# A change to a kernel

A Trainium2 kernel in Tile for eight cores. Each change is traced through the code before it is run; then its result is given, and at the end why.

## The inputs

From the reference program:

~~~python
kernel_name = 'mk_flamingo_gated_d1_seqx_r4_e62d9c'
~~~

The reference program's inputs, by name, type and shape, before any split over the cores:

~~~text
x: bfloat16 [32, 128, 256]
ctx_1024: bfloat16 [32, 128, 256]
g_xattn: bfloat16 [1]
g_ffn: bfloat16 [1]
L0_xattn_Wt: bfloat16 [128, 128]
L0_xattn_Wp: bfloat16 [128, 128]
L0_xattn_Wg: bfloat16 [128, 128]
L0_xattn_Wz: bfloat16 [8, 16, 16]
L0_xattn_gamma: bfloat16 [128]
L0_xattn_beta: bfloat16 [128]
L0_ffn_Wq: bfloat16 [512, 256]
L0_ffn_keys: bfloat16 [4, 128, 2, 64]
L0_ffn_down_embed: bfloat16 [4096, 256]
L0_ffn_up_embed: bfloat16 [4096, 256]
L0_ffn_Wg: bfloat16 [1024, 256]
L0_ffn_Wu: bfloat16 [1024, 256]
L0_ffn_Wd: bfloat16 [256, 1024]
~~~

## The kernel

This version passes the check below.

~~~python
import concourse.bass as bass
from concourse import mybir
BF = mybir.dt.bfloat16
F32 = mybir.dt.float32
U32 = mybir.dt.uint32
U16 = mybir.dt.uint16
ALU = mybir.AluOpType
AF = mybir.ActivationFunctionType
AX = mybir.AxisListType
PSUM = bass.MemoryType.PSUM
P = 128
NB = 4
D = 256
NIX = 32
EPS = 1e-5
ORDER = """
S.1.0 H.1 a.0 Y a.0 S.1.1 a.0 a.0 I.1 D.0.0 a.0 H.0 a.0 a.0 M.0.0 z a.1 s.0.0 z I.8 z D.0.1 z a.1 e.0.0 z a.1 D.0.2 z
a.1 s.0.1 z a.1 D.0.3 a.1 s.0.2 a.1 a.1 M.0.1 h s.0.3 a.1 h M.0.2 e.0.1 a.1 h M.0.3 e.0.2 a.1 h M.0.4 a.1 e.0.3 h a.1
h h M.0.5 e.0.4 a.1 M.0.6 n.0 h e.0.5 N.0 a.1 M.0.7 h e.0.6 a.1 h a.1 T.0 S.0.1 h t.0 h a.1 h D.0.4 e.0.7 a.0 H.2 n.1
a.0 a.0 D.0.5 s.0.4 a.0 a.0 N.1 D.0.6 a.0 s.0.5 a.0 a.0 H.3 T.1 a.0 s.0.6 D.0.7 a.0 t.1 a.0 a.0 D.0.8 a.0 s.0.7 E a.0
a.0 a.0 S.3.0 a.0 s.0.8 a.0 a.0 S.3.1 a.0 a.0 i.3.0 a.0 a.1 S.2.0 a.0 q.0 i.3.1 M.1.0 a.1 b.0 Q.0 a.1 M.1.1 b.0 e.1.0
a.1 e.1.1 b.0 b.0 b.0 i.2.0 b.0 b.0 g.1.0.G b.0 a.1 b.0 a.1 M.1.2 b.0 a.1 b.0 a.1 M.1.3 b.0 e.1.2 g.0.0.V g.0.1.G
M.1.4 b.0 e.1.3 M.1.5 b.0 e.1.4 o.0.G M.1.6 e.1.5 M.1.7 e.1.6 D.0.9 e.1.7 D.0.10 s.0.9 a.1 g.1.1.G a.1 a.1 G.0.0 a.2
q.1 a.1 s.0.10 D.0.11 a.2 v.0.0.0 b.1 g.0.2.G D.0.12 g.0.3.V v.0.0.1 b.1 D.0.13 s.0.11 a.2 F.0.m s.0.12 b.1 a.2 a.2
s.0.13 a.2 a.2 a.3 Q.1 D.0.14 a.3 v.0.0.2 b.1 D.0.15 b.1 v.0.0.3 b.1 b.1 b.1 S.2.1 a.3 s.0.14 b.1 a.3 G.0.1 b.1 a.3
i.2.1 b.1 D.1.0 a.3 v.0.1.0 b.1 a.2 b.1 v.0.1.1 s.0.15 b.1 o.1.G v.0.1.2 D.1.1 v.0.1.3 D.1.2 s.1.0 s.1.1 D.1.3 a.2
w.0.1.G s.1.2 a.2 G.1.0 a.2 s.1.3 a.2 a.2 D.1.4 a.2 v.1.0.0 a.2 D.1.5 a.3 v.1.0.1 a.2 a.3 D.1.6 a.2 v.1.0.2 w.0.0.G
a.3 F.0.1 v.1.0.3 a.2 a.3 a.2 a.3 s.1.4 a.2 a.3 G.1.1 s.1.5 a.2 a.2 a.3 s.1.6 D.1.7 a.2 a.3 w.0.3.G a.2 v.1.1.0 a.3
F.0.0 a.2 a.3 v.1.1.1 a.2 a.2 a.3 v.1.1.2 D.1.8 a.2 a.2 a.3 v.1.1.3 a.2 D.1.9 a.3 q.2 b.2 s.1.7 w.1.0.G F.0.3 a.3 b.2
Q.2 s.1.8 a.3 b.2 s.1.9 D.1.10 b.2 b.2 b.2 b.2 D.1.11 b.2 s.1.10 a.3 b.2 w.1.1.G a.3 D.1.12 b.2 a.3 s.1.11 b.2 a.3
D.1.13 b.2 s.1.12 a.3 b.2 D.1.14 s.1.13 b.2 D.1.15 s.1.14 o.2.G F.1.1 s.1.15 F.1.0 a.3 a.3 a.3 q.3 w.0.2.V w.1.2.G
G.2.0 Q.3 a.3 F.0.2 v.2.0.0 g.1.2.V b.3 v.2.0.1 b.3 F.1.m v.2.0.2 w.1.3.G v.2.0.3 f.0.V b.3 b.3 G.2.1 b.3 b.3 b.3 b.3
F.1.2 v.2.1.0 b.3 b.3 b.3 v.2.1.1 g.1.3.G b.3 F.1.3 v.2.1.2 b.3 v.2.1.3 A.0 b.3 L f.1.A w.2.3.G o.3.V F.2.m w.2.2.V
w.2.0.V G.3.0 w.2.1.G F.2.3 d.0.3 v.3.0.0 v.3.0.1 b.3 F.2.2 v.3.0.2 A.1 m.0.1 G.3.1 m.0.0 m.0.2 F.2.1 v.3.1.0 d.1.2
v.3.1.1 m.1.0 F.2.0 d.1.3 m.1.1 f.2.V U.0 A.2 U.1
""".split()
OPEN = min(ORDER.index(e) for e in ORDER if e == "G.0.0" or e.startswith("F.0"))
def input_shard_spec():
    s = (("core_a", "core_b", "hbm"), None, None)
    return {"x": s, "ctx_1024": s}
def kernel(tc, ins, outs):
    nc = tc.nc
    out = outs[0]
    V, S, T, G = nc.vector, nc.scalar, nc.tensor, nc.gpsimd
    RG = [list(range(8))]
    ET = mybir.EngineType
    order = {ET.PE, ET.Activation, ET.DVE, ET.Pool}
    with tc.manual_schedule(engines=order), tc.tile_pool(name="const", bufs=1) as cp, tc.tile_pool(name="work", bufs=2) as wp:
        hp_cm = tc.tile_pool(name="head", bufs=1)
        hp = hp_cm.__enter__()
        xr = ins["x"].rearrange("b c d -> c b d")
        cr = ins["ctx_1024"].rearrange("b c d -> c b d")
        xt = [cp.tile([P, 2, D], BF, name="xt%d" % i) for i in range(2)]
        ct = [cp.tile([P, 2, D], BF, name="ct%d" % i) for i in range(2)]
        wx = cp.tile([P, 3, P], BF, name="wx")
        wz = cp.tile([P, 16], BF, name="wz")
        gam = cp.tile([P, 4], BF, name="gam")
        nc.sync.dma_start(out=xt[0][:], in_=xr[:, 0:2])
        S.dma_start(out=wz[:], in_=ins["L0_xattn_Wz"].rearrange("g o c -> (g o) c"))
        nc.sync.dma_start(out=ct[0][:], in_=cr[:, 0:2])
        S.dma_start(out=wx[:, 0, :], in_=ins["L0_xattn_Wt"][:, :])
        nc.sync.dma_start(out=wx[:, 1, :], in_=ins["L0_xattn_Wp"][:, :])
        S.dma_start(out=wx[:, 2, :], in_=ins["L0_xattn_Wg"][:, :])
        nc.sync.dma_start(out=xt[1][:], in_=xr[:, 2:4])
        nc.sync.dma_start(out=ct[1][:], in_=cr[:, 2:4])
        keysT = cp.tile([P, 512], BF, name="keysT")
        wq = cp.tile([P, 4, D], BF, name="wq")
        for p in range(2):
            nc.sync.dma_start(
                out=wq[p * 64:(p + 1) * 64],
                in_=ins["L0_ffn_Wq"][p * 256:(p + 1) * 256, :].rearrange("(h n) d -> n h d", h=4),
            )
        nc.sync.dma_start_transpose(out=keysT[:], in_=ins["L0_ffn_keys"].rearrange("h k p n -> (h k) (p n)"))
        dnT = [cp.tile([P, 2, 2048], BF, name="dnT%d" % q) for q in range(2)]
        for q in range(2):
            nc.sync.dma_start_transpose(out=dnT[q][:], in_=ins["L0_ffn_down_embed"][q * 2048:(q + 1) * 2048, :])
        wgfT = cp.tile([P, 2, 1024], BF, name="wgfT")
        wufT = cp.tile([P, 2, 1024], BF, name="wufT")
        nc.sync.dma_start_transpose(out=wgfT[:], in_=ins["L0_ffn_Wg"][:, :])
        nc.sync.dma_start_transpose(out=wufT[:], in_=ins["L0_ffn_Wu"][:, :])
        wdT = cp.tile([P, 8, D], BF, name="wdT")
        nc.sync.dma_start_transpose(out=wdT[:], in_=ins["L0_ffn_Wd"][:, :])
        up = cp.tile([P, NIX, D], BF, name="up")
        nc.sync.dma_start(out=up[:], in_=ins["L0_ffn_up_embed"].rearrange("(a p) d -> p a d", p=P))
        mhalf = cp.tile([P, 2], F32, name="mhalf")
        ones = cp.tile([P, P], BF, name="ones")
        one = cp.tile([P, 1], F32, name="one")
        G.memset(one[:], 1.0)
        spun = cp.tile([P, 256], BF, name="spun")
        warm = cp.tile([P, 1], F32, name="warm")
        ident = cp.tile([P, P], BF, name="ident")
        gm = cp.tile([P, 8, 16], BF, name="gm")
        V.memset(spun[:], 0.0)
        V.memset(mhalf[:], -0.5)
        S.activation(warm[:], mhalf[:, 0:1], AF.Silu)
        G.memset(ones[:], 1.0)
        G.affine_select(out=ident[:], in_=ones[:], pattern=[[-1, P]], compare_op=ALU.is_equal, fill=0.0,
                        base=0, channel_multiplier=1)
        G.affine_select(out=gm[:], in_=ones[:].rearrange("p (a b) -> p a b", b=16), pattern=[[-16, 8], [0, 16]],
                        compare_op=ALU.is_ge, fill=0.0, base=0, channel_multiplier=1)
        G.affine_select(out=gm[:], in_=gm[:], pattern=[[16, 8], [0, 16]],
                        compare_op=ALU.is_ge, fill=0.0, base=15, channel_multiplier=-1)
        for c, n in ((2, "g_xattn"), (3, "g_ffn")):
            G.dma_start(out=gam[:, c:c + 1], in_=ins[n].rearrange("(o c) -> o c", o=1).to_broadcast([P, 1]))
        for c, n in ((0, "gamma"), (1, "beta")):
            G.dma_start(out=gam[:, c:c + 1], in_=ins["L0_xattn_" + n].rearrange("(c o) -> c o", o=1))
        gm16 = cp.tile([P, P], F32, name="gm16")
        gth = cp.tile([P, 2], F32, name="gth")
        tgg = cp.tile([P, 2], F32, name="tgg")
        hnc = [cp.tile([P, D], F32, name="hnc%d" % b) for b in range(NB)]
        hnT = [cp.tile([P, 2, 2 * P], BF, name="hnT%d" % i) for i in range(2)]
        AT = cp.tile([P, 2, 1024], BF, name="AT")
        sil = [cp.tile([P, NIX, 2 * P], BF, name="sil%d" % i) for i in range(2)]
        aT = [cp.tile([P, 8, 2 * P], BF, name="aT%d" % i) for i in range(2)]
        mine = [cp.tile([P, D], BF, name="mine%d" % b) for b in range(3)]
        every = [cp.tile([P, 8, D], BF, name="every%d" % b) for b in range(NB)]
        last_m = [cp.tile([P, P], BF, name="last_m%d" % c) for c in range(2)]
        with tc.tile_pool(name="psm", bufs=3, space=PSUM) as pm:
            pw_cm = tc.tile_pool(name="ps1", bufs=1, space=PSUM)
            ps = pw_cm.__enter__()
            wxT = cp.tile([P, 2, P], BF, name="wxT")
            w2T = cp.tile([P, P], BF, name="w2T")
            def fold_pg():
                ptr = pm.tile([P, 2, P], BF, name="mm")
                for i in range(2):
                    T.transpose(ptr[:, i, :], wx[:, 1 + i, :], ident[:])
                S.activation(wxT[:], ptr[:], AF.Copy)
            wzbT = cp.tile([P, P], BF, name="wzbT")
            def fold_z():
                wzbd = cp.tile([P, 8, 16], BF, name="wzbd")
                V.tensor_tensor(out=wzbd[:], in0=gm[:], in1=wz[:].unsqueeze(1).to_broadcast([P, 8, 16]), op=ALU.mult)
                ptr2 = pm.tile([P, P], BF, name="mm")
                T.transpose(ptr2[:], wzbd[:].rearrange("p a b -> p (a b)"), ident[:])
                V.tensor_copy(wzbT[:], ptr2[:])
            def fold_t():
                pw2 = pm.tile([P, P], F32, name="mm")
                T.matmul(pw2[:], lhsT=wx[:, 0, :], rhs=wzbT[:], start=True, stop=True)
                V.tensor_copy(w2T[:], pw2[:])
            class Pair:
                def __init__(self, hf):
                    self.hf, self.x2, self.c2, self.hn = hf, xt[hf], ct[hf], [None, None]
                def new(self, shape, name, dt=F32):
                    t = hp.tile(shape, dt, name="%s_%d" % (name, self.hf))
                    setattr(self, name, t)
                    return t
                def rsqrt(self, name, var):
                    ve = self.new([P, 2], "ve" + name)
                    V.tensor_scalar(ve[:], var, EPS, None, op0=ALU.add)
                    G.tensor_tensor(out=self.new([P, 2], name)[:], in0=ve[:], in1=mhalf[:], op=ALU.pow)
                def x_stats(self):
                    st, mv = self.new([P, 2, 6], "st"), self.new([P, 2, 2], "mv")
                    for i in range(2):
                        V.bn_stats(st[:, i, :], self.x2[:, i, :])
                    for i in range(2):
                        V.bn_aggr(mv[:, i, :], st[:, i, :])
                    self.rsqrt("rs", mv[:, :, 1])
                def x_shift(self):
                    V.scalar_tensor_tensor(out=self.new([P, 2], "nb")[:], in0=self.mv[:, :, 0], scalar=-1.0, in1=self.rs[:],
                                           op0=ALU.mult, op1=ALU.mult)
                def x_norm(self, i):
                    if i == 0:
                        self.new([P, 2, D], "xn", BF)
                    S.activation(self.xn[:, i, :], self.x2[:, i, :], AF.Identity, bias=self.nb[:, i:i + 1], scale=self.rs[:, i:i + 1])
                def p_mm(self):
                    self.pp = ps.tile([P, 2, D], F32, name="pp")
                    T.matmul(self.pp[:], lhsT=wxT[:, 0, :], rhs=self.xn[:], start=True, stop=True)
                def g_mm0(self):
                    self.pg = ps.tile([P, 2, D], F32, name="pg")
                    T.matmul(self.pg[:], lhsT=wxT[:, 1, :], rhs=self.c2[:], start=True, stop=True)
                def g_mm1(self):
                    S.activation(self.new([P, 2, D], "gsb")[:], self.pg[:], AF.Copy)
                def y_mm(self):
                    self.py = ps.tile([P, 2, D], F32, name="py%d" % self.hf)
                    T.matmul(self.py[:], lhsT=w2T[:], rhs=self.c2[:], start=True, stop=True)
                def zt_(self):
                    zt = self.new([P, 2, D], "z")
                    S.activation(zt[:], self.c2[:], AF.Copy, scale=gth[:, 0:1])
                def z_(self):
                    G.tensor_tensor(out=self.z[:], in0=self.z[:], in1=self.x2[:], op=ALU.add)
                def y_stats(self):
                    self.new([P, 2, 3], "sp"), self.new([P, 2, 6], "sty"), self.new([P, 2, 2], "mvy")
                    for i in range(2):
                        V.bn_stats(self.sty[:, i, :], self.py[:, i, :])
                def att(self, i):
                    sp, mvy = self.sp, self.mvy
                    V.bn_aggr(mvy[:, i, :], self.sty[:, i, :])
                    jk = wp.tile([P, D], BF, name="jk")
                    V.scalar_tensor_tensor(out=jk[:], in0=self.pp[:, i, :], scalar=2.0, in1=self.gsb[:, i, :],
                                           op0=ALU.mult, op1=ALU.mult, accum_out=sp[:, i, 0:1])
                    V.tensor_copy(sp[:, i, 1:2], mvy[:, i, 0:1])
                    V.scalar_tensor_tensor(out=sp[:, i, 2:3], in0=mvy[:, i, 0:1], scalar=mvy[:, i, 0:1], in1=mvy[:, i, 1:2],
                                           op0=ALU.mult, op1=ALU.add)
                def sums(self):
                    self.pgs = pm.tile([P, 2, 3], F32, name="mm")
                    T.matmul(self.pgs[:], lhsT=gm16[:], rhs=self.sp[:], start=True, stop=True)
                def a_var(self):
                    g, t1, t2 = self.pgs, self.new([P, 2], "t1"), self.new([P, 2], "t2")
                    gs = self.new([P, 2, 3], "gs")
                    V.tensor_copy(gs[:], g[:])
                    yield
                    V.tensor_tensor(out=t1[:], in0=gs[:, :, 1], in1=gs[:, :, 1], op=ALU.mult)
                    yield
                    V.tensor_tensor(out=t2[:], in0=gs[:, :, 0], in1=gs[:, :, 0], op=ALU.mult)
                    yield
                    V.tensor_tensor(out=t1[:], in0=gs[:, :, 2], in1=t1[:], op=ALU.subtract)
                    yield
                    V.tensor_tensor(out=t2[:], in0=t1[:], in1=t2[:], op=ALU.mult)
                    yield
                    ve = self.new([P, 2], "verv")
                    V.tensor_scalar(ve[:], t2[:], EPS, None, op0=ALU.add)
                    yield
                    G.tensor_tensor(out=self.new([P, 2], "rv")[:], in0=ve[:], in1=mhalf[:], op=ALU.pow)
                    yield
                def h_(self):
                    sc, cb = self.new([P, 2], "sc"), self.new([P, 2], "cb")
                    sth, mvh = self.new([P, 2, 6], "sth"), self.new([P, 2, 2], "mvh")
                    ve, self.rs2, self.nb2 = self.new([P, 2], "veh"), self.new([P, 2], "rs2"), self.new([P, 2], "nb2")
                    V.scalar_tensor_tensor(out=sc[:], in0=self.gs[:, :, 0], scalar=tgg[:, 0:1], in1=self.rv[:], op0=ALU.mult, op1=ALU.mult)
                    yield
                    for i in range(2):
                        b = 2 * self.hf + i
                        V.scalar_tensor_tensor(out=hnc[b][:], in0=self.py[:, i, :], scalar=sc[:, i:i + 1], in1=self.z[:, i, :],
                                               op0=ALU.mult, op1=ALU.add)
                        yield
                        V.bn_stats(sth[:, i, :], hnc[b][:])
                        yield
                        V.bn_aggr(mvh[:, i, :], sth[:, i, :])
                        yield
                        V.tensor_scalar(ve[:, i:i + 1], mvh[:, i, 1:2], EPS, None, op0=ALU.add)
                        yield
                        G.tensor_tensor(out=self.rs2[:, i:i + 1], in0=ve[:, i:i + 1], in1=mhalf[:, :1], op=ALU.pow)
                        yield
                    V.tensor_tensor(out=cb[:], in0=sc[:], in1=self.gs[:, :, 1], op=ALU.mult)
                    yield
                    V.tensor_scalar(cb[:], cb[:], -1.0, tgg[:, 1:2], op0=ALU.mult, op1=ALU.add)
                    yield
                def h_nb(self, i):
                    V.scalar_tensor_tensor(out=self.nb2[:, i:i + 1], in0=self.mvh[:, i, 0:1], scalar=-1.0, in1=self.rs2[:, i:i + 1],
                                           op0=ALU.mult, op1=ALU.mult)
                def h_norm(self, i, E):
                    x = hnc[2 * self.hf + i]
                    self.hn[i] = hn = wp.tile([P, D], BF, name="hn%d" % i)
                    if E is S:
                        S.activation(hn[:], x[:], AF.Identity, bias=self.nb2[:, i:i + 1], scale=self.rs2[:, i:i + 1])
                    else:
                        E.tensor_scalar(hn[:], x[:], self.rs2[:, i:i + 1], self.nb2[:, i:i + 1], op0=ALU.mult, op1=ALU.add)
                def h_tr(self, i):
                    self.hn[i], hn = pm.tile([P, 2, P], BF, name="mm"), self.hn[i]
                    for k in range(2):
                        T.transpose(self.hn[i][:, k, :], hn[:, k * P:(k + 1) * P], ident[:])
                def h_out(self, i):
                    return S.activation(hnT[self.hf][:, :, i * P:(i + 1) * P], self.hn[i][:], AF.Copy)
                def h_shift(self, i):
                    x = hnc[2 * self.hf + i]
                    G.tensor_scalar(x[:], x[:], self.cb[:, i:i + 1], None, op0=ALU.add)
            def fold_keys():
                for p in range(2):
                    for dc in range(2):
                        pa = pm.tile([P, 512], F32, name="mm")
                        for h in range(4):
                            T.matmul(pa[:, h * P:(h + 1) * P], lhsT=wq[p * 64:(p + 1) * 64, h, dc * P:(dc + 1) * P],
                                     rhs=keysT[p * 64:(p + 1) * 64, h * P:(h + 1) * P], start=True, stop=True)
                        S.activation(AT[:, dc, p * 512:(p + 1) * 512], pa[:], AF.Copy)
                        yield
            sims, acc, psim = {}, {}, {}
            def score(b, hf):
                if b >= 2 and b not in sims:
                    sim = cp.tile([P, 8, P], F32, name="sim%d" % b)
                    sims[b] = [sim[:, 0:4, :], sim[:, 4:8, :]]
                pS = ps.tile([P, 512], F32, name=(("pg", "pp"), ("py0", "junk"))[b][hf]) if b < 2 else pm.tile([P, 512], F32, name="mm")
                psim[b, hf, "mm"] = [T.matmul(pS[:], lhsT=hnT[b // 2][:, k, (b % 2) * P:(b % 2 + 1) * P],
                                              rhs=AT[:, k, hf * 512:(hf + 1) * 512], start=(k == 0), stop=(k == 1)) for k in range(2)]
                if b < 2:
                    sims.setdefault(b, [None, None])[hf] = pS[:].rearrange("p (h k) -> p h k", k=P)
                psim[b, hf] = pS
            def score_out(b, hf):
                S.activation(sims[b][hf], psim[b, hf][:], AF.Copy)
            def down(pr, u):
                acc["D", pr, u] = pw = pm.tile([P, 2, 256], F32, name="mm")
                for i in range(2):
                    ix = 2 * u + i
                    for k in range(2):
                        T.matmul(pw[:, i], lhsT=dnT[ix // 16][:, k, (ix % 16) * P:(ix % 16 + 1) * P], rhs=hnT[pr][:, k, :],
                                 start=(k == 0), stop=(k == 1))
            def down_out(pr, u):
                S.activation(sil[pr][:, 2 * u:2 * u + 2, :], acc.pop(("D", pr, u))[:], AF.Silu)
            def mlp(pr, n):
                acc["M", pr, n] = pw = pm.tile([P, 2, 256], F32, name="mm")
                for i in range(2):
                    c = n // 2 * 2 + i
                    for k in range(2):
                        T.matmul(pw[:, i], lhsT=(wgfT, wufT)[n % 2][:, k, c * P:(c + 1) * P], rhs=hnT[pr][:, k, :],
                                 start=(k == 0), stop=(k == 1))
            def mlp_out(pr, n):
                gated[pr, n] = e = wp.tile([P, 2, 256], BF, name=("sg", "su")[n % 2], bufs=5)
                S.activation(e[:], acc.pop(("M", pr, n))[:], (AF.Silu, AF.Copy)[n % 2])
            gated = {}
            def gate(pr, u, E):
                E.tensor_tensor(out=aT[pr][:, 2 * u:2 * u + 2, :], in0=gated.pop((pr, 2 * u))[:], in1=gated.pop((pr, 2 * u + 1))[:], op=ALU.mult)
            iota = cp.tile([P, P], BF, name="iota")
            iota8 = cp.tile([P, 8, 8, 8], BF, name="iota8")
            st_ = {}
            def pick_a(b):
                sim = sims[b]
                m8 = wp.tile([P, 8, 8], F32, name="m8")
                mi = wp.tile([P, 8, 8], U32, name="mi")
                for i in range(9):
                    if i < 8:
                        V.max(out=m8[:, i, :], in_=sim[i // 4][:, i % 4, :])
                        yield
                    if i > 0:
                        V.max_index(out=mi[:, i - 1, :], in_max=m8[:, i - 1, :], in_values=sim[(i - 1) // 4][:, (i - 1) % 4, :])
                        yield
                cand = wp.tile([P, 4, 8, 8], F32, name="cand")
                V.tensor_tensor(out=cand[:], in0=m8[:, 0:4, :].unsqueeze(3).to_broadcast([P, 4, 8, 8]),
                                in1=m8[:, 4:8, :].unsqueeze(2).to_broadcast([P, 4, 8, 8]), op=ALU.add)
                yield
                mib = wp.tile([P, 8, 8], BF, name="mib")
                V.tensor_copy(mib[:], mi[:])
                yield
                s8 = wp.tile([P, 4, 8], F32, name="s8")
                pk = wp.tile([P, 4, 8], U16, name="pk")
                for h in range(5):
                    if h < 4:
                        V.max(out=s8[:, h, :], in_=cand[:, h].rearrange("p a b -> p (a b)"))
                        yield
                    if h > 0:
                        V.max_index(out=pk[:, h - 1, :], in_max=s8[:, h - 1, :], in_values=cand[:, h - 1].rearrange("p a b -> p (a b)"))
                        yield
                dd = wp.tile([P, 4, 8], F32, name="dd")
                st_[b] = {"dd": dd, "mib": mib}
                V.tensor_tensor(out=dd[:], in0=s8[:], in1=s8[:, :, 0:1].to_broadcast([P, 4, 8]), op=ALU.subtract)
                yield
                ab = wp.tile([P, 2, 32, 2], U16, name="ab")
                pk2 = pk[:].rearrange("p h k -> p (h k)").unsqueeze(2).to_broadcast([P, 32, 2])
                V.tensor_scalar(ab[:, 0], pk2, 3, None, op0=ALU.logical_shift_right)
                yield
                V.tensor_scalar(ab[:, 1], pk2, 7, None, op0=ALU.bitwise_and)
                yield
                eq = wp.tile([P, 8, 8, 8], BF, name="eq")
                st_[b].update(eq=eq, ab=ab)
                V.tensor_tensor(out=eq[:].rearrange("p s k (a t) -> p (s k) a t", t=2),
                                in0=iota8[:].rearrange("p s k (a t) -> p (s k) a t", t=2),
                                in1=ab[:].rearrange("p s k t -> p (s k) t").unsqueeze(2).to_broadcast([P, 64, 4, 2]), op=ALU.is_equal)
                yield
            def pick_t(b):
                th = wp.tile([P, 4, 8], F32, name="th")
                S.activation(th[:], st_[b]["dd"][:], AF.Tanh, scale=0.5)
                st_[b]["th"] = th
            def pick_d(b):
                dn = wp.tile([P, 4, 8], F32, name="dn")
                S.activation(dn[:], st_[b]["th"][:], AF.Identity, bias=one[:], scale=-1.0)
                st_[b]["dn"] = dn
            hot = {}
            def pick_b(b):
                eq, mib = st_[b]["eq"], st_[b]["mib"]
                V.tensor_tensor(out=eq[:], in0=eq[:], in1=mib[:].unsqueeze(2).to_broadcast([P, 8, 8, 8]), op=ALU.mult)
                yield
                idx = wp.tile([P, 8, 8], BF, name="idx")
                with nc.allow_low_precision("sum of one nonzero small integer"):
                    V.tensor_reduce(out=idx[:], in_=eq[:], axis=AX.X, op=ALU.add)
                yield
                cl = wp.tile([P, 4, 8], BF, name="cl")
                V.tensor_scalar(cl[:], idx[:, 0:4], 31.5, 127.0, op0=ALU.is_ge, op1=ALU.mult)
                yield
                th, dn = st_[b]["th"], st_[b]["dn"]
                V.reciprocal(dn[:], dn[:])
                yield
                pack = wp.tile([P, 3, 4, 8], BF, name="pack")
                V.tensor_scalar(pack[:, 0], idx[:, 0:4], 31.0, None, op0=ALU.min)
                yield
                ee = wp.tile([P, 4, 8], F32, name="ee")
                V.scalar_tensor_tensor(out=ee[:], in0=th[:], scalar=1.0, in1=dn[:], op0=ALU.add, op1=ALU.mult)
                yield
                V.tensor_tensor(out=pack[:, 1], in0=idx[:, 4:8], in1=cl[:], op=ALU.max)
                yield
                zs = wp.tile([P, 4], F32, name="zs")
                V.tensor_reduce(out=zs[:], in_=ee[:], axis=AX.X, op=ALU.add)
                yield
                V.reciprocal(zs[:], zs[:])
                yield
                V.tensor_tensor(out=pack[:, 2], in0=ee[:], in1=zs[:].unsqueeze(2).to_broadcast([P, 4, 8]), op=ALU.mult)
                yield
                pT = wp.tile([P, 3, 32], BF, name="pT")
                V.transpose(out=pT[:].rearrange("p a b -> p (a b)"), in_=pack[:].rearrange("p a b c -> p (a b c)"))
                yield
                T2 = wp.tile([P, 3, 32, 2], BF, name="T2")
                V.tensor_copy(T2[:], pT[:].unsqueeze(3).to_broadcast([P, 3, 32, 2]))
                yield
                oA = wp.tile([P, 32, 32], BF, name="oA")
                oB = wp.tile([P, 32, P], BF, name="oB")
                hot[b] = (oA, oB, T2)
                V.tensor_tensor(out=pairs(oA[:]), in0=iot(32, 32), in1=row(T2[:, 0], 32), op=ALU.is_equal)
                yield
                cut = (0, 16, 32) if b == 3 else (0, 32)
                for g0, g1 in zip(cut, cut[1:]):
                    V.tensor_tensor(out=pairs(oB[:, g0:g1, :]), in0=iot(P, g1 - g0), in1=row(T2[:, 1, g0:g1], P), op=ALU.is_equal)
                    yield
            def pairs(ap):
                return ap.rearrange("p g (a t) -> p g a t", t=2)
            def iot(n, g):
                return iota[:, 0:n].rearrange("p (a t) -> p a t", t=2).unsqueeze(1).to_broadcast([P, g, n // 2, 2])
            def row(r, n):
                return r.unsqueeze(2).to_broadcast([P, r.shape[1], n // 2, 2])
            def pick_w(b, E):
                oA, oB, T2 = hot[b]
                E.tensor_tensor(out=pairs(oA[:]), in0=pairs(oA[:]), in1=row(T2[:, 2], 32), op=ALU.mult)
            def steps(gen, n=99):
                for _ in range(n):
                    if next(gen, 0) == 0:
                        return
            def spin(n):
                junk = ps.tile([P, 256], F32, name="junk")
                for _ in range(n):
                    T.matmul(junk[:], lhsT=spun[:, :P], rhs=spun[:], start=True, stop=True)
            gXs, pgs, pos, begun = {}, {}, {}, {}
            def spread(b, q):
                oA, oB = hot[b][:2]
                if q == 0:
                    gXs[b] = gp.tile([P, NIX, P], BF, name="gX")
                pgs[b, q] = pg4 = pG.tile([P, 4, 16, 32], F32, name="pg4")
                for g in range(16):
                    for j in range(4):
                        T.matmul(pg4[:, j, g, :], lhsT=oB[32 * j:32 * j + 32, 16 * q + g, :],
                                 rhs=oA[32 * j:32 * j + 32, 16 * q + g, :], start=True, stop=True,
                                 tile_position=(32 * j, 0))
            def tok(t, q, j, t0=0):
                t0 += 32 * j + 16 * q
                return t[:, :, t0:t0 + 16]
            def pgx(ap):
                return ap.rearrange("p x g -> p g x")
            taken = {}
            def apart(b, q, who, inst):
                both = taken.setdefault((b, q), {"S": [], "V": []})
                both[who].append(inst)
                for other in both["V" if who == "S" else "S"]:
                    tc.declare_no_dep(inst.ins, other.ins, reason="other PSUM banks, other tokens of gX")
            def spread_out(b, q, j):
                apart(b, q, "S", S.activation(pgx(tok(gXs[b], q, j)), pgs[b, q][:, j], AF.Copy))
            def spread_weigh(b, q, j):
                apart(b, q, "V", V.tensor_tensor(out=pgx(tok(gXs[b], q, j)), in0=pgs[b, q][:, j],
                                                 in1=pgx(tok(sil[b // 2], q, j, (b % 2) * P)), op=ALU.mult))
            def weigh_tok(b, q, j):
                V.tensor_tensor(out=tok(gXs[b], q, j), in0=tok(gXs[b], q, j), in1=tok(sil[b // 2], q, j, (b % 2) * P), op=ALU.mult)
            def weigh(b, c, E):
                gX, cs = gXs[b], slice(8 * c, 8 * c + 8)
                E.tensor_tensor(out=gX[:, cs, :], in0=gX[:, cs, :], in1=sil[b // 2][:, cs, (b % 2) * P:(b % 2 + 1) * P], op=ALU.mult)
            def fin(b, c):
                if b not in pos:
                    pos[b], begun[b] = pm.tile([P, D], F32, name="mm") if b == 1 else pso.tile([P, D], F32, name="po"), 0
                for n in range(8):
                    if c == "m":
                        l, r = aT[b // 2][:, n, (b % 2) * P:(b % 2 + 1) * P], wdT[:, n, :]
                    else:
                        l, r = gXs[b][:, 8 * int(c) + n, :], up[:, 8 * int(c) + n, :]
                    T.matmul(pos[b][:], lhsT=l, rhs=r, start=(begun[b] == 0), stop=(begun[b] == 39))
                    begun[b] += 1
            fos = {}
            def fin_take(b, e):
                if e == "V":
                    V.scalar_tensor_tensor(out=mine[b][:], in0=pos[b][:], scalar=gth[:, 1:2], in1=hnc[b][:], op0=ALU.mult, op1=ALU.add)
                else:
                    fos[b] = fo = wp.tile([P, D], F32, name="fo")
                    S.activation(fo[:], pos[b][:], AF.Copy, scale=gth[:, 1:2])
            def send(src, dst, sem):
                inc = cc.remote_dma_broadcast_einops(dst, src, remote_sem=sem, repeat="R p f -> S p R f")
                cc.wait_inc(sem, inc, acquire=[dst])
            def store(b):
                nc.sync.dma_start(out=out.rearrange("(r b) c d -> b c r d", r=8)[b], in_=every[b][:])
            def fin_out(b):
                if b in fos:
                    G.tensor_tensor(out=mine[b][:], in0=fos[b][:], in1=hnc[b][:], op=ALU.add)
                send(mine[b][:], every[b][:], cc.sems[b])
                store(b)
            dcs = [slice(c * P, (c + 1) * P) for c in range(2)]
            def last_mlp():
                pos[3] = [pm.tile([P, P], F32, name="mm") for _ in range(2)]
                for c in range(2):
                    for i in range(8):
                        T.matmul(pos[3][c][:], lhsT=aT[1][:, i, P:2 * P], rhs=wdT[:, i, dcs[c]], start=(i == 0), stop=False)
            def last_up(c):
                for ix in range(NIX):
                    T.matmul(pos[3][c][:], lhsT=gXs[3][:, ix, :], rhs=up[:, ix, dcs[c]], start=False, stop=(ix == NIX - 1))
            def last_out():
                for c in range(2):
                    V.scalar_tensor_tensor(out=last_m[c][:], in0=pos[3][c][:], scalar=gth[:, 1:2], in1=hnc[3][:, dcs[c]],
                                           op0=ALU.mult, op1=ALU.add)
                    send(last_m[c][:], every[3][:, :, dcs[c]], cc.sems[3 + c])
                store(3)
            pa, pb, h1 = [pick_a(b) for b in range(4)], [pick_b(b) for b in range(4)], []
            def shares():
                for e in every:
                    G.tensor_copy(e[:, 0, 0:1], hnc[3][:, 0:1])
            def iotas(n):
                if n == "8":
                    G.iota(iota8[:], pattern=[[0, 8], [0, 8], [1, 8]], base=0, channel_multiplier=0, allow_small_or_imprecise_dtypes=True)
                else:
                    G.iota(iota[:], pattern=[[1, P]], base=0, channel_multiplier=0, allow_small_or_imprecise_dtypes=True)
            E_ = {"V": V, "G": G}
            stages = {
                "Y": lambda: H1.sums(), "z": lambda: next(av),
                "S": lambda b, h: score(int(b), int(h)), "i": lambda b, h: score_out(int(b), int(h)),
                "h": lambda: next(h1[0]), "n": lambda i: H1.h_nb(int(i)), "N": lambda i: H1.h_norm(int(i), G),
                "T": lambda i: H1.h_tr(int(i)), "t": lambda i: H1.h_out(int(i)), "I": iotas,
                "H": lambda b: (H0, H1)[int(b) // 2].h_shift(int(b) % 2), "E": shares,
                "D": lambda p, u: down(int(p), int(u)), "s": lambda p, u: down_out(int(p), int(u)),
                "M": lambda p, u: mlp(int(p), int(u)), "e": lambda p, u: mlp_out(int(p), int(u)),
                "g": lambda p, u, e: gate(int(p), int(u), E_[e]),
                "a": lambda b: next(pa[int(b)]), "b": lambda b: next(pb[int(b)]),
                "q": lambda b: pick_t(int(b)), "Q": lambda b: pick_d(int(b)), "o": lambda b, e: pick_w(int(b), E_[e]),
                "G": lambda b, q: spread(int(b), int(q)), "v": lambda b, q, j: spread_out(int(b), int(q), int(j)),
                "d": lambda q, j: spread_weigh(3, int(q), int(j)), "m": lambda q, j: weigh_tok(3, int(q), int(j)),
                "w": lambda b, c, e: weigh(int(b), int(c), E_[e]), "F": lambda b, c: fin(int(b), c),
                "f": lambda b, e: fin_take(int(b), e), "A": lambda b: fin_out(int(b)),
                "L": last_mlp, "U": lambda c: last_up(int(c)),
            }
            def stage(e):
                k, *a = e.split(".")
                stages[k](*a)
            H0, H1 = Pair(0), Pair(1)
            spin(14)
            H0.x_stats()
            fold_z()
            fold_pg()
            H0.x_shift()
            fold_t()
            H0.y_mm()
            H0.g_mm0()
            H0.x_norm(0)
            H0.x_norm(1)
            H1.x_stats()
            V.tensor_scalar(gm16[:], gm[:].rearrange("p a b -> p (a b)"), 1.0 / 16.0, None, op0=ALU.mult)
            H0.y_stats()
            H0.p_mm()
            H0.g_mm1()
            S.activation(gth[:], gam[:, 2:4], AF.Tanh)
            spin(9)
            H0.att(0)
            H0.att(1)
            H0.sums()
            H0.zt_()
            H0.z_()
            H1.x_shift()
            V.tensor_scalar(tgg[:], gam[:, 0:2], gth[:, 0:1], None, op0=ALU.mult)
            H1.g_mm0()
            H1.y_mm()
            H1.g_mm1()
            spin(6)
            H1.x_norm(0)
            H1.x_norm(1)
            H1.p_mm()
            steps(H0.a_var())
            H1.zt_()
            H1.y_stats()
            fold, h0 = fold_keys(), H0.h_()
            steps(fold, 2)
            steps(h0, 8)
            H0.h_nb(0)
            H0.h_norm(0, S)
            steps(fold, 1)
            spin(8)
            steps(h0, 3)
            H1.z_()
            H1.att(0)
            H0.h_nb(1)
            steps(h0, 1)
            H0.h_norm(1, V)
            steps(h0)
            H0.h_tr(0)
            H0.h_out(0)
            spin(2)
            steps(fold)
            score(0, 0)
            H0.h_tr(1)
            i_out = H0.h_out(1)
            for m in psim[0, 0, "mm"]:
                tc.declare_no_dep(i_out.ins, m.ins, reason="columns of the other tile")
            H1.att(1)
            av = H1.a_var()
            h1.append(H1.h_())
            for e in ORDER[:OPEN]:
                stage(e)
            pw_cm.__exit__(None, None, None)
            hp_cm.__exit__(None, None, None)
            with tc.tile_pool(name="gx", bufs=3) as gp, tc.tile_pool(name="psG", bufs=1, space=PSUM) as pG, tc.tile_pool(name="pso", bufs=1, space=PSUM) as pso, \
                    tc.collective(replica_groups=RG, shared_outs=[e[:] for e in every], sems=5) as cc:
                for e in ORDER[OPEN:]:
                    stage(e)
                last_out()
~~~

## The check

Each version is built for the chip and then run in the instruction-level simulator with its race detector on. The run must end, and the outputs must be finite and agree with the reference within bounds. A version can fail by a data race, a semaphore race, a deadlock, NaN or inf, wrong values, a read of memory that it has not written, or a refusal by the build. The simulator fills memory that was never written with NaN and refuses most reads of bytes that still belong to an earlier tile. Tile gives a tile its slot at its first write; tiles of one tag take their slots in the order in which the code first writes them, while other ready work may be reordered; a deadlock over slots is found when the kernel is built.

## Change 1, to the kernel above

~~~diff
--- before.py
+++ after.py
@@ -14,25 +14,25 @@
 NIX = 32
 EPS = 1e-5
 ORDER = """
-S.1.0 H.1 a.0 Y a.0 S.1.1 a.0 a.0 I.1 D.0.0 a.0 H.0 a.0 a.0 M.0.0 z a.1 s.0.0 z I.8 z D.0.1 z a.1 e.0.0 z a.1 D.0.2 z
-a.1 s.0.1 z a.1 D.0.3 a.1 s.0.2 a.1 a.1 M.0.1 h s.0.3 a.1 h M.0.2 e.0.1 a.1 h M.0.3 e.0.2 a.1 h M.0.4 a.1 e.0.3 h a.1
-h h M.0.5 e.0.4 a.1 M.0.6 n.0 h e.0.5 N.0 a.1 M.0.7 h e.0.6 a.1 h a.1 T.0 S.0.1 h t.0 h a.1 h D.0.4 e.0.7 a.0 H.2 n.1
-a.0 a.0 D.0.5 s.0.4 a.0 a.0 N.1 D.0.6 a.0 s.0.5 a.0 a.0 H.3 T.1 a.0 s.0.6 D.0.7 a.0 t.1 a.0 a.0 D.0.8 a.0 s.0.7 E a.0
-a.0 a.0 S.3.0 a.0 s.0.8 a.0 a.0 S.3.1 a.0 a.0 i.3.0 a.0 a.1 S.2.0 a.0 q.0 i.3.1 M.1.0 a.1 b.0 Q.0 a.1 M.1.1 b.0 e.1.0
-a.1 e.1.1 b.0 b.0 b.0 i.2.0 b.0 b.0 g.1.0.G b.0 a.1 b.0 a.1 M.1.2 b.0 a.1 b.0 a.1 M.1.3 b.0 e.1.2 g.0.0.V g.0.1.G
-M.1.4 b.0 e.1.3 M.1.5 b.0 e.1.4 o.0.G M.1.6 e.1.5 M.1.7 e.1.6 D.0.9 e.1.7 D.0.10 s.0.9 a.1 g.1.1.G a.1 a.1 G.0.0 a.2
-q.1 a.1 s.0.10 D.0.11 a.2 v.0.0.0 b.1 g.0.2.G D.0.12 g.0.3.V v.0.0.1 b.1 D.0.13 s.0.11 a.2 F.0.m s.0.12 b.1 a.2 a.2
-s.0.13 a.2 a.2 a.3 Q.1 D.0.14 a.3 v.0.0.2 b.1 D.0.15 b.1 v.0.0.3 b.1 b.1 b.1 S.2.1 a.3 s.0.14 b.1 a.3 G.0.1 b.1 a.3
-i.2.1 b.1 D.1.0 a.3 v.0.1.0 b.1 a.2 b.1 v.0.1.1 s.0.15 b.1 o.1.G v.0.1.2 D.1.1 v.0.1.3 D.1.2 s.1.0 s.1.1 D.1.3 a.2
-w.0.1.G s.1.2 a.2 G.1.0 a.2 s.1.3 a.2 a.2 D.1.4 a.2 v.1.0.0 a.2 D.1.5 a.3 v.1.0.1 a.2 a.3 D.1.6 a.2 v.1.0.2 w.0.0.G
-a.3 F.0.1 v.1.0.3 a.2 a.3 a.2 a.3 s.1.4 a.2 a.3 G.1.1 s.1.5 a.2 a.2 a.3 s.1.6 D.1.7 a.2 a.3 w.0.3.G a.2 v.1.1.0 a.3
-F.0.0 a.2 a.3 v.1.1.1 a.2 a.2 a.3 v.1.1.2 D.1.8 a.2 a.2 a.3 v.1.1.3 a.2 D.1.9 a.3 q.2 b.2 s.1.7 w.1.0.G F.0.3 a.3 b.2
-Q.2 s.1.8 a.3 b.2 s.1.9 D.1.10 b.2 b.2 b.2 b.2 D.1.11 b.2 s.1.10 a.3 b.2 w.1.1.G a.3 D.1.12 b.2 a.3 s.1.11 b.2 a.3
-D.1.13 b.2 s.1.12 a.3 b.2 D.1.14 s.1.13 b.2 D.1.15 s.1.14 o.2.G F.1.1 s.1.15 F.1.0 a.3 a.3 a.3 q.3 w.0.2.V w.1.2.G
-G.2.0 Q.3 a.3 F.0.2 v.2.0.0 g.1.2.V b.3 v.2.0.1 b.3 F.1.m v.2.0.2 w.1.3.G v.2.0.3 f.0.V b.3 b.3 G.2.1 b.3 b.3 b.3 b.3
-F.1.2 v.2.1.0 b.3 b.3 b.3 v.2.1.1 g.1.3.G b.3 F.1.3 v.2.1.2 b.3 v.2.1.3 A.0 b.3 L f.1.A w.2.3.G o.3.V F.2.m w.2.2.V
-w.2.0.V G.3.0 w.2.1.G F.2.3 d.0.3 v.3.0.0 v.3.0.1 b.3 F.2.2 v.3.0.2 A.1 m.0.1 G.3.1 m.0.0 m.0.2 F.2.1 v.3.1.0 d.1.2
-v.3.1.1 m.1.0 F.2.0 d.1.3 m.1.1 f.2.V U.0 A.2 U.1
+H.1 a.0 a.0 a.0 S.1.0 a.0 I.8 a.0 a.0 S.1.1 a.0 a.1 H.0 a.1 Y a.1 M.0.0 z a.1 a.1 S.0.1 I.1 z e.0.0 z z a.1 D.0.0 z
+a.1 z a.1 M.0.1 z a.1 s.0.0 a.1 a.1 M.0.2 a.1 e.0.1 h a.1 M.0.3 a.1 e.0.2 g.0.0.G a.1 M.0.4 h e.0.3 a.1 M.0.5 h e.0.4
+g.0.1.G a.1 M.0.6 e.0.5 h a.1 h M.0.7 a.1 a.0 e.0.6 a.0 h D.0.1 h e.0.7 g.0.2.G a.0 D.0.2 n.0 h s.0.1 a.0 D.0.3 h
+s.0.2 a.0 h g.0.3.G D.0.4 a.0 s.0.3 a.0 a.0 D.0.5 a.0 s.0.4 a.0 h D.0.6 a.0 s.0.5 a.0 a.0 a.0 N.0 D.0.7 n.1 s.0.6 a.0
+a.0 a.0 N.1 D.0.8 a.0 s.0.7 a.0 a.0 h a.0 T.0 a.0 s.0.8 h T.1 a.0 H.3 a.1 t.0 b.0 D.0.9 t.1 a.1 q.0 a.1 S.3.0 b.0 Q.0
+E s.0.9 D.0.10 H.2 a.1 a.1 i.3.0 a.1 D.1.0 a.1 a.1 s.0.10 b.0 b.0 D.0.11 b.0 q.1 b.0 b.0 s.1.0 b.0 a.1 S.3.1 b.0 a.1
+s.0.11 b.0 a.1 D.1.1 i.3.1 b.0 b.1 M.1.0 Q.1 b.0 s.1.1 a.3 M.1.1 b.0 e.1.0 M.1.2 b.0 e.1.1 o.0.G M.1.3 e.1.2 M.1.4
+e.1.3 M.1.5 e.1.4 M.1.6 e.1.5 b.1 g.1.0.G G.0.0 e.1.6 a.3 M.1.7 b.1 b.1 v.0.0.0 g.1.1.G b.1 b.1 S.2.0 b.1 e.1.7 b.1
+a.3 b.1 S.2.1 a.3 i.2.0 b.1 a.3 g.1.2.G F.0.m b.1 i.2.1 a.2 a.2 v.0.0.1 a.2 a.2 g.1.3.G D.0.12 a.2 v.0.0.2 a.2 a.2
+D.0.13 v.0.0.3 a.2 a.2 D.0.14 a.2 s.0.12 a.2 a.2 s.0.13 G.0.1 a.2 a.2 s.0.14 a.2 D.1.2 a.2 a.2 v.0.1.0 D.1.3 a.2 a.2
+v.0.1.1 a.2 D.1.4 a.2 a.2 v.0.1.2 a.2 a.2 a.2 a.2 v.0.1.3 a.2 a.2 a.2 b.1 q.2 a.2 s.1.2 w.0.1.G b.1 s.1.3 D.1.5 b.1
+s.1.4 D.0.15 s.1.5 D.1.6 s.0.15 o.1.G F.0.1 Q.2 s.1.6 b.2 D.1.7 a.3 b.2 D.1.8 s.1.7 w.0.3.G a.3 G.1.0 a.3 s.1.8 b.2
+b.2 D.1.9 a.3 v.1.0.0 a.3 D.1.10 b.2 b.2 v.1.0.1 b.2 b.2 a.3 D.1.11 b.2 v.1.0.2 a.3 w.0.0.G b.2 a.3 F.0.3 v.1.0.3 b.2
+a.3 s.1.9 b.2 a.3 b.2 s.1.10 G.1.1 s.1.11 b.2 D.1.12 o.2.G v.1.1.0 F.0.0 s.1.12 v.1.1.1 D.1.13 v.1.1.2 D.1.14 a.3
+v.1.1.3 a.3 w.0.2.G F.1.m a.3 s.1.13 a.3 w.1.1.V s.1.14 w.1.0.V G.2.0 a.3 L a.3 v.2.0.0 a.3 w.1.3.G a.3 a.3 v.2.0.1
+a.3 a.3 a.3 F.0.2 a.3 a.3 q.3 v.2.0.2 a.3 v.2.0.3 b.3 F.1.0 Q.3 b.3 w.1.2.G f.0.A b.3 b.3 F.1.3 b.3 b.3 b.3 b.3 b.3
+b.3 G.2.1 b.3 A.0 F.1.1 b.3 v.2.1.0 b.3 v.2.1.1 b.3 F.1.2 v.2.1.2 v.2.1.3 o.3.V F.2.m w.2.2.G w.2.0.V G.3.0 f.1.V
+F.2.0 b.3 v.3.0.0 v.3.0.1 w.2.1.G D.1.15 v.3.0.2 m.0.0 m.0.1 F.2.2 s.1.15 d.0.3 m.0.2 G.3.1 w.2.3.V A.1 F.2.1 v.3.1.0
+d.1.3 v.3.1.1 d.1.2 F.2.3 m.1.1 m.1.0 f.2.V U.0 A.2 U.1
 """.split()
 OPEN = min(ORDER.index(e) for e in ORDER if e == "G.0.0" or e.startswith("F.0"))
 def input_shard_spec():
@@ -569,12 +569,12 @@
             H0.h_tr(0)
             H0.h_out(0)
             spin(2)
-            steps(fold)
             score(0, 0)
             H0.h_tr(1)
             i_out = H0.h_out(1)
             for m in psim[0, 0, "mm"]:
                 tc.declare_no_dep(i_out.ins, m.ins, reason="columns of the other tile")
+            steps(fold)
             H1.att(1)
             av = H1.a_var()
             h1.append(H1.h_())
~~~

### Trace

**Step 1, the hunks.** Hunk 1 replaces the whole ORDER string. It moves the tokens that issue PE, Activation, DVE and Pool work, touching `sims`, `hnT`, `sil`, `aT`, `gX`, tag "mm" (3 PSUM slots), "pg4", "po", and the two-slot `wp` tags. Hunk 2 moves the last `steps(fold)` from before `score(0, 0)` to after `H0.h_out(1)`. It touches AT and the order of "mm" tiles.

**Step 2, hunk 2.** Does `score(0, 0)` now read AT before it is written? It reads `AT[:, k, hf * 512:(hf + 1) * 512]`, which is columns 0:512 for k=0,1. `fold_keys` runs p=0,dc=0; p=0,dc=1; p=1,dc=0; p=1,dc=1. `steps(fold, 2)` has written both p=0 blocks, and `steps(fold, 1)` the third. Only `AT[:, 1, 512:1024]` is late, and its first reader is S.1.1, inside ORDER. The "mm" order becomes h_tr(0), h_tr(1), fold, each evacuated right after its writer. The undeclared dependency `i_out` against the score matmuls covers hnT columns 128:256 against 0:128, which are disjoint. This closes.

**Step 3, generators at the start of ORDER.** `pick_a` makes 30 yields. Call 8 is `V.max` with i=4, which reads `sim[1]`. For b=0 that entry is None until S.0.1. Before S.0.1 the a.0 tokens number 3+1+2+1 = 7, and the eighth comes after M.0.7. For b=1, S.1.0 and S.1.1 both precede the first a.1. The seven z tokens end before the first h. n.0 follows h number 7 (rs2[0] is made at 6), n.1 follows h 11, and H.3 and H.2 follow h 13, where `cb` is final.

**Step 4, the pool close at OPEN.** OPEN is the index of G.0.0. By then a.0 and a.1 have run 30 times each, so the PSUM scores in "pg", "pp", "py0", "junk" are consumed. All h, H, n and N tokens have run too, so no `hp` tile is read later. The banks afterwards are 3 + 4 + 1 = 8.

**Step 5, the "mm" slots.** The check here is that each new tile has the third one back released.
- First trips: M.0.1 needs the tile of Y, read by z number 1; M.0.2 needs e.0.0; M.0.3 needs s.0.0. All are earlier.
- Middle: T.0 needs s.0.6, T.1 needs s.0.7, D.0.9 needs s.0.8, S.3.0 needs t.0, D.0.10 needs t.1. All are earlier.
- End: F.1.m takes a slot for `pos[1]` after s.1.12, and L takes two after s.1.13 and s.1.14. Three slots are now held for long. D.1.15 comes later still; its slot is that of `pos[1]`, which `f.1.V` reads, and `f.1.V` stands before D.1.15. No cycle.

**Step 6, two-slot tags with b=3 starting before b=2.** m8 is written in the order 0, 1, 3, 2. The third and fourth tiles need a.0 call 17 and a.1 call 17, both long past.

**Step 7, final sums.** F.0 runs m,1,3,0,2 and then f.0; F.1 runs m,0,3,1,2 and then f.1; F.2 runs m,0,2,1,3 and then f.2. Each F.b.c follows its w.b.c. F.2.m takes "po" after f.0. The third reuse of gX, by b=3, follows F.0.2.

**Step 8, who writes sil[1] before its readers.** `down_out` writes `sil[pr][:, 2 * u:2 * u + 2, :]`, so u=15 alone fills rows 30 and 31. The passing order had `D.1.15 s.1.14 o.2.G F.1.1 s.1.15` well before any b=3 weighting. The new order ends:

`w.2.1.G D.1.15 v.3.0.2 m.0.0 m.0.1 F.2.2 s.1.15 d.0.3 m.0.2`

Readers by chunk: w.2.0, w.2.1 and w.2.2 read rows 0:24, written by u=0..11. w.2.3 reads 24:32 and comes after s.1.15. w.1.3 uses `sil[b // 2]` = sil[0], complete since s.0.15.

What does m.0.0 read? `weigh_tok(3, 0, 0)` takes `tok(sil[b // 2], q, j, (b % 2) * P)`, and `tok` returns `t[:, :, t0:t0 + 16]`. That is sil[1], all 32 rows, tokens 128:144. Rows 30 and 31 are included. m.0.1 reads the same rows at tokens 160:176.

Can s.1.15 overtake? It stands after both in the code, so the dependency seen is write after read: the activation waits for the two multiplies. DVE and Activation are both in `engines=order`, so each keeps its own written order. Nothing else writes these rows: sil[1] is a `const` tile with its own name and no memset.

**Step 9, consequence.** In m.0.0 the DVE multiplies gX of b=3 by bytes never written, in the rows 30 and 31 for 32 tokens in all. The simulator's fill there is NaN. gX[3] then feeds `last_up`, so NaN would also reach output rows of tile 3. d.0.3, m.0.2, d.1.x and m.1.x follow s.1.15 and are sound.

**Step 10, weighing.** The slot, generator and pool checks close. One fault stands and is certain on every schedule: m.0.0 and m.0.1 read sil[1] rows 30:32 ahead of their only writer. The first thing met is the read of unwritten memory; NaN is its downstream form. The forecast is a failure as an uninitialized read, with NaN the nearest alternative name.

Verdict before the run: it reads memory that it has not written, or goes out of bounds (chance of passing: 3 in 100).

### Result

The version read memory that it had not written, or went out of bounds.

~~~text
concourse.bass_interp.WorkerFailure: Worker process crashed during simulation: 1 (exit code 1), 2 (exit code 1), 3 (exit code 1), 4 (exit code 1), 5 (exit code 1), 6 (exit code 1), 7 (exit code 1), 8 (exit code 1)
Worker 1 raised RuntimeError: Attempt to read data for sbuf tensor sil1_167 (id: 39) accessed memory that's partially uninitialized
(The other workers' errors are in this exception's `raised`, and on stderr.)
~~~

## Trying a fix

Step 8 found this fault. The message's `sil1_167` is likely the const tile named "sil1", `sil[1]`; its unwritten part is rows 30 and 31, which m.0.0 and m.0.1 read before s.1.15. The repair must put that writer ahead of both; D.1.15 already stands early enough.

~~~diff
--- before.py
+++ after.py
@@ -32,5 +32,5 @@
 a.3 a.3 a.3 F.0.2 a.3 a.3 q.3 v.2.0.2 a.3 v.2.0.3 b.3 F.1.0 Q.3 b.3 w.1.2.G f.0.A b.3 b.3 F.1.3 b.3 b.3 b.3 b.3 b.3
 b.3 G.2.1 b.3 A.0 F.1.1 b.3 v.2.1.0 b.3 v.2.1.1 b.3 F.1.2 v.2.1.2 v.2.1.3 o.3.V F.2.m w.2.2.G w.2.0.V G.3.0 f.1.V
-F.2.0 b.3 v.3.0.0 v.3.0.1 w.2.1.G D.1.15 v.3.0.2 m.0.0 m.0.1 F.2.2 s.1.15 d.0.3 m.0.2 G.3.1 w.2.3.V A.1 F.2.1 v.3.1.0
+F.2.0 b.3 v.3.0.0 v.3.0.1 w.2.1.G D.1.15 v.3.0.2 s.1.15 m.0.0 m.0.1 F.2.2 d.0.3 m.0.2 G.3.1 w.2.3.V A.1 F.2.1 v.3.1.0
 d.1.3 v.3.1.1 d.1.2 F.2.3 m.1.1 m.1.0 f.2.V U.0 A.2 U.1
 """.split()
~~~

With s.1.15 before m.0.0, every row of `sil[1]` is written before `weigh_tok` reads it. The new wait runs from DVE to Activation to D.1.15 on PE. D.1.15 needs the slot of `pos[1]`, freed by f.1.V, which stands earlier on DVE, so no cycle forms. G.3.1 still follows all four evacuations of G.3.0. The b.3 tokens number 15, matching `pick_b(3)`. A race elsewhere in the new order, hidden by the crash, is the main remaining risk. Chance of passing: 90 in 100.

The patched version passed the check.

The run confirms that with `s.1.15` ahead of `m.0.0` and `m.0.1` the whole new order passes, so the race that the forecast allowed for did not appear in the check; the patched version was not run on a chip. The patch cures the fault. It makes those two multiplies wait for `D.1.15` and its activation, which write rows that they read, so it adds only an order that their data needs. Moving both tokens behind `s.1.15` would also mend it.

## Why change 1 failed

Dependencies are drawn from the order of emission. A writer emitted after a reader gives only a write-after-read dependency, so nothing makes the multiply wait for its data. The passing kernel was protected by `F.1.1 s.1.15`, ahead of every `m` and `d` token. A chip would be harmed too: it would multiply `gX` by leftover SBUF bytes, which `last_up` then sums into tile 3 (not run).

The trace in hindsight. Step 8 decided it: it followed the last slice of `sil[1]` to its two early readers, and the passing run of the patched version, which moves only `s.1.15`, bears it out.

Two steps contain a slip. Step 7 speaks of "The third reuse of gX, by b=3". The pool `gx` has `bufs=3` and four `gX` tiles are made, so b=3 makes the first and only reuse; that it follows `F.0.2` holds. Step 9 gives `m.0.0` all 32 tokens: it reads 16 of them, 128:144, and `m.0.1` reads the other 16.

The deciding recounts in steps 3 to 5 hold: 30 yields, the 7 early `a.0`, the 13 `h` yields, 8 banks, and D.1.15 taking the slot that `f.1.V` frees. The patched version keeps those orders and passed.

To carry over. When a hand-written issue order is permuted, list for each reader of a tile filled in slices the last writer of the slices that it reads, and check that it is emitted first. Readers that take all rows, such as `weigh_tok`, need every slice, unlike the chunked `weigh`.
